# A change to a kernel

A Trainium2 kernel in Tile for eight cores. Each change is traced through the code before it is run; then its result is given, and at the end why.

## The inputs

From the reference program:

~~~python
kernel_name = 'mk_xattn_ffn_d1_seqx_r8_baec4b'
~~~

The reference program's inputs, by name, type and shape, before any split over the cores:

~~~text
x: bfloat16 [4, 256, 128]
ctx_1024: bfloat16 [4, 1601, 128]
L0_xattn_Wq: bfloat16 [128, 128]
L0_xattn_bq: bfloat16 [128]
L0_xattn_Wk: bfloat16 [128, 128]
L0_xattn_bk: bfloat16 [128]
L0_xattn_Wv: bfloat16 [128, 128]
L0_xattn_bv: bfloat16 [128]
L0_xattn_Wo: bfloat16 [128, 128]
L0_xattn_bo: bfloat16 [128]
L0_ffn_Wr: bfloat16 [8, 128]
L0_ffn_W1: bfloat16 [8, 128, 512]
L0_ffn_b1: bfloat16 [8, 512]
L0_ffn_Wo: bfloat16 [512, 128]
L0_ffn_bo: bfloat16 [128]
L0_ffn_gamma: bfloat16 [128]
L0_ffn_beta: bfloat16 [128]
~~~

## The kernel

This version passes the check below.

~~~python
from contextlib import ExitStack
from concourse import mybir
from concourse.masks import make_identity
A = mybir.AluOpType
AF = mybir.ActivationFunctionType
X = mybir.AxisListType.X
BF = mybir.dt.bfloat16
F32 = mybir.dt.float32
U32 = mybir.dt.uint32
NK = 1601
NC = 13
NKP = NC * 128
H = 16
TGT = 801.0
NCOUNT = 6
NG = 4
GS = 4
STAGGER = 0.75
def _method(g, p, i):
    if i == 3 and 1 <= p <= 3:
        return "A"
    if i < 2 and 1 <= p <= 4:
        return "M"
    return "D"
def input_shard_spec():
    return {
        "x": (("core_a", "core_b"), "hbm", None),
        "ctx_1024": (("core_a", "core_b"), None, None),
    }
def kernel(tc, ins, outs):
    nc = tc.nc
    with (
        ExitStack() as ES,
        tc.sbuf_pool(name="cst", bufs=1) as C,
        tc.sbuf_pool(name="work", bufs=1) as W,
        tc.sbuf_pool(name="rot", bufs=3) as R,
    ):
        zer = C.tile([128, 512], BF, name="zer")
        nc.vector.memset(zer[:], 0.0)
        ctx = C.tile([128, NC, 128], BF, name="ctx")
        nc.vector.memset(ctx[:, 12, :], 0.0)
        cin = ins["ctx_1024"][0]
        nc.sync.dma_start(out=ctx[:, 0:12, :], in_=cin[0:1536, :].rearrange("(p c) d -> p c d", c=12))
        xt = C.tile([128, 128], BF, name="xt")
        nc.scalar.dma_start(out=xt[:], in_=ins["x"][0])
        nc.sync.dma_start(out=ctx[0:65, 12, :], in_=cin[1536:1601, :])
        wraw = C.tile([128, 4, 128], BF, name="wraw")
        wnames = ["L0_xattn_Wk", "L0_xattn_Wq", "L0_xattn_Wv", "L0_xattn_Wo"]
        nc.scalar.dma_start(out=wraw[:, 0, :], in_=ins[wnames[0]][:, :])
        nc.sync.dma_start(out=wraw[:, 1, :], in_=ins[wnames[1]][:, :])
        bq = C.tile([128, 1], BF, name="bq")
        nc.sync.dma_start(out=bq[:], in_=ins["L0_xattn_bq"][:].rearrange("(p o) -> p o", o=1))
        nc.sync.dma_start(out=wraw[:, 2, :], in_=ins[wnames[2]][:, :])
        nc.sync.dma_start(out=wraw[:, 3, :], in_=ins[wnames[3]][:, :])
        wr = C.tile([8, 128], BF, name="wr")
        nc.sync.dma_start(out=wr[:], in_=ins["L0_ffn_Wr"][:, :])
        bcs = C.tile([128, 3, 128], BF, name="bcs")
        for i, n in enumerate(["L0_xattn_bv", "L0_ffn_gamma", "L0_ffn_beta"]):
            nc.sync.dma_start(out=bcs[:, i, :], in_=ins[n][:].rearrange("(o d) -> o d", o=1).broadcast_to([128, 128]))
        brow = C.tile([1, 2, 128], BF, name="brow")
        nc.sync.dma_start(out=brow[:, 0, :], in_=ins["L0_xattn_bo"][:].rearrange("(o d) -> o d", o=1))
        nc.sync.dma_start(out=brow[:, 1, :], in_=ins["L0_ffn_bo"][:].rearrange("(o d) -> o d", o=1))
        bcol = C.tile([128, 1], BF, name="bcol")
        nc.sync.dma_start(out=bcol[:], in_=ins["L0_xattn_bo"][:].rearrange("(p o) -> p o", o=1))
        b1 = C.tile([8, 512], BF, name="b1")
        nc.sync.dma_start(out=b1[:], in_=ins["L0_ffn_b1"][:, :])
        w1 = C.tile([128, 8, 512], BF, name="w1")
        nc.sync.dma_start(out=w1[:], in_=ins["L0_ffn_W1"].rearrange("e d i -> d e i"))
        wo2 = C.tile([128, 4, 128], BF, name="wo2")
        nc.sync.dma_start(out=wo2[:], in_=ins["L0_ffn_Wo"].rearrange("(c p) d -> p c d", p=128))
        idb = C.tile([128, 128], BF, name="idb")
        make_identity(nc, idb[:])
        hmf = C.tile([128, 16], F32, name="hmf")
        nc.gpsimd.memset(hmf[:], 1.0)
        nc.gpsimd.affine_select(out=hmf[:], in_=hmf[:], compare_op=A.is_ge, fill=0.0, base=0,
                                pattern=[[-8, 16]], channel_multiplier=1)
        nc.gpsimd.affine_select(out=hmf[:], in_=hmf[:], compare_op=A.is_ge, fill=0.0, base=7,
                                pattern=[[8, 16]], channel_multiplier=-1)
        mhalf = C.tile([128, 1], F32, name="mhalf")
        nc.vector.memset(mhalf[:], -0.5)
        mone = C.tile([128, 1], F32, name="mone")
        nc.vector.memset(mone[:], -1.0)
        ones = C.tile([128, 128], BF, name="ones")
        nc.vector.memset(ones[:], 1.0)
        hmb = C.tile([128, 16], BF, name="hmb")
        nc.vector.tensor_copy(hmb[:], hmf[:])
        negi = C.tile([128, 128], BF, name="negi")
        def layernorm_stats(src, eps, nm):
            st = W.tile([128, 6], F32, name=nm + "s")
            ag = W.tile([128, 2], F32, name=nm + "a")
            rs = W.tile([128, 1], F32, name=nm + "r")
            nc.vector.bn_stats(out=st[:], in_=src)
            nc.vector.bn_aggr(out=ag[:], in_=st[:])
            nc.vector.tensor_scalar(rs[:], ag[:, 1:2], eps, None, op0=A.add)
            nc.gpsimd.tensor_tensor(rs[:], rs[:], mhalf[:], op=A.pow)
            return ag, rs
        cT = C.tile([128, NKP], BF, name="cT")
        kT = C.tile([128, NKP], BF, name="kT")
        nc.vector.memset(kT[:, NK:NKP], 0.0)
        wT = C.tile([128, 4, 128], BF, name="wT")
        wkT, wqT, wvT, woT = (wT[:, i, :] for i in range(4))
        qT = W.tile([128, 128], BF, name="qT")
        qz = W.tile([128, 16, 128], BF, name="qz")
        kmean = W.tile([128, 1], F32, name="kmean")
        def head_mask(g, eng):
            eng.tensor_tensor(
                qz[:, 4 * g:4 * g + 4, :],
                qT[:].rearrange("p (o q) -> p o q", o=1).broadcast_to([128, 4, 128]),
                hmb[:, 4 * g:4 * g + 4].rearrange("p (h o) -> p h o", o=1).broadcast_to([128, 4, 128]), op=A.mult)
        with tc.psum_pool(name="pro", bufs=1) as PP:
            warm = PP.tile([128, 512], F32, name="warm")
            for i in range(7):
                nc.tensor.matmul(warm[:], zer[:, 0:128], zer[:], start=True, stop=True)
            mps = PP.tile([128, 512], F32, name="mps")
            for c in range(NC):
                nc.tensor.matmul(mps[:, 0:1], ctx[:, c, :], ones[:, 0:1], start=c == 0, stop=c == NC - 1)
            cps = [PP.tile([128, 1024], BF, name=f"cps{j}") for j in range(2)]
            for c in range(NC):
                nc.tensor.transpose(cps[c // 8][:, (c % 8) * 128:(c % 8 + 1) * 128], ctx[:, c, :], idb[:])
            wps = warm[:].bitcast(BF)
            nc.tensor.transpose(wps[:, 0:128], wraw[:, 0, :], idb[:])
            nc.vector.tensor_copy(wkT, wps[:, 0:128])
            nc.scalar.copy(cT[:, 0:512], cps[0][:, 0:512])
            nc.vector.tensor_copy(cT[:, 512:1024], cps[0][:, 512:1024])
            nc.scalar.copy(cT[:, 1024:1664], cps[1][:, 0:640])
            sums = W.tile([128, 1], F32, name="sums")
            nc.vector.tensor_copy(sums[:], mps[:, 0:1])
            mhl = W.tile([128, 2], BF, name="mhl")
            nc.vector.tensor_scalar(mhl[:, 0:1], sums[:], 1.0 / NK, None, op0=A.mult)
            nc.vector.scalar_tensor_tensor(mhl[:, 1:2], sums[:], 1.0 / NK, mhl[:, 0:1], op0=A.mult, op1=A.subtract)
            nc.tensor.matmul(mps[:, 2:4], wkT, mhl[:], start=True, stop=True)
            nkm = W.tile([128, 1], F32, name="nkm")
            nc.vector.tensor_reduce(kmean[:], mps[:, 2:4], axis=X, op=A.add)
            nc.vector.tensor_scalar(nkm[:], kmean[:], -1.0, None, op0=A.mult)
            ag, rs = layernorm_stats(xt[:], 1e-5, "l1")
            xn = W.tile([128, 128], BF, name="xn")
            nc.vector.tensor_scalar(xn[:], xt[:], ag[:, 0:1], rs[:, 0:1], op0=A.subtract, op1=A.mult)
            qps = PP.tile([128, 512], F32, name="qps")
            qpb = qps[:].bitcast(BF)
            nc.tensor.transpose(qpb[:, 0:128], wraw[:, 1, :], idb[:])
            nc.vector.tensor_copy(wqT, qpb[:, 0:128])
            nc.tensor.transpose(qpb[:, 128:256], xn[:], idb[:])
            xnT = W.tile([128, 128], BF, name="xnT")
            nc.vector.tensor_copy(xnT[:], qpb[:, 128:256])
            nc.tensor.matmul(qps[:, 256:384], wqT, xnT[:], start=True, stop=True)
            bqf = W.tile([128, 1], F32, name="bqf")
            nc.vector.tensor_copy(bqf[:], bq[:])
            nc.vector.tensor_scalar(qT[:], qps[:, 256:384], bqf[:, 0:1], 8.0 ** -0.5, op0=A.add, op1=A.mult)
            head_mask(0, nc.vector)
            for j, (lo, hi) in enumerate([(0, 512), (512, 1024), (1024, 1536), (1536, NK)]):
                kps = PP.tile([128, 512], F32, tag="kps", name="kps", bufs=3)
                nc.tensor.matmul(kps[:, 0:hi - lo], wkT, cT[:, lo:hi], start=True, stop=True)
                if j % 2 == 0:
                    nc.scalar.activation(kT[:, lo:hi], kps[:, 0:hi - lo], AF.Identity, bias=nkm[:, 0:1])
                else:
                    nc.vector.tensor_scalar(kT[:, lo:hi], kps[:, 0:hi - lo], kmean[:, 0:1], None, op0=A.subtract)
            for i in (2, 3):
                nc.tensor.transpose(wps[:, i * 128:(i + 1) * 128], wraw[:, i, :], idb[:])
            nc.vector.tensor_copy(wT[:, 2:4, :], wps[:, 256:512].rearrange("p (a b) -> p a b", a=2))
        PB = tc.psum_pool(name="big", bufs=3, reuse_waits="tile")
        PM = tc.psum_pool(name="misc", bufs=1, reuse_waits="tile")
        PB, PM = ES.enter_context(PB), ES.enter_context(PM)
        nc.vector.tensor_scalar(negi[:], idb[:], -1.0e30, None, op0=A.mult)
        y = C.tile([128, H, NK + 1], BF, name="y")
        negmask = [C.tile([128, NKP], BF, name=f"nm{i}") for i in range(4)]
        for m in negmask:
            nc.gpsimd.memset(m[:, NK:NKP], 0.0)
        def scores(g):
            for i in range(GS):
                h = g * GS + i
                for j in range(2):
                    lo, hi = (0, 1024) if j == 0 else (1024, NK)
                    yps = PB.tile([128, 1024], F32, tag="big", name="yps")
                    for a in range(lo, hi, 512):
                        b = min(hi, a + 512)
                        nc.tensor.matmul(yps[:, a - lo:b - lo], qz[:, h, :], kT[:, a:b], start=True, stop=True)
                    if g == 0 and j == 1:
                        nc.vector.tensor_copy(y[:, h, lo:hi], yps[:, 0:hi - lo])
                    else:
                        nc.scalar.copy(y[:, h, lo:hi], yps[:, 0:hi - lo])
        scores(0)
        head_mask(1, nc.vector)
        head_mask(2, nc.gpsimd)
        head_mask(3, nc.gpsimd)
        gps = PM.tile([128, 512], F32, tag="m", name="gps")
        for c in range(NC):
            nc.tensor.matmul(gps[:, 0:128], ctx[:, c, :], ctx[:, c, :], start=c == 0, stop=c == NC - 1)
        gram = W.tile([128, 128], BF, name="gram")
        nc.vector.tensor_scalar(gram[:], gps[:, 0:128], 1.0 / NK, None, op0=A.mult)
        t1p = PM.tile([128, 512], F32, tag="m", name="t1p")
        nc.tensor.matmul(t1p[:, 0:128], gram[:], wkT, start=True, stop=True)
        t1 = W.tile([128, 128], BF, name="t1")
        nc.vector.tensor_copy(t1[:], t1p[:, 0:128])
        cvp = PM.tile([128, 512], F32, tag="m", name="cvp")
        nc.tensor.matmul(cvp[:, 0:128], wkT, t1[:], start=True, stop=True)
        cvb = W.tile([128, 128], BF, name="cvb")
        nc.vector.tensor_tensor(cvb[:].rearrange("p (h d) -> p h d", d=8),
                                cvp[:, 0:128].rearrange("p (h d) -> p h d", d=8),
                                hmf[:].rearrange("p (h o) -> p h o", o=1).broadcast_to([128, 16, 8]), op=A.mult)
        qcp = PM.tile([128, 512], F32, tag="m", name="qcp")
        nc.tensor.matmul(qcp[:, 0:128], cvb[:], qT[:], start=True, stop=True)
        prod = W.tile([128, 128], BF, name="prod")
        nc.vector.tensor_tensor(prod[:], qcp[:, 0:128], qT[:], op=A.mult)
        s2p = PM.tile([128, 512], F32, tag="m", name="s2p")
        nc.tensor.matmul(s2p[:, 0:16], prod[:], hmb[:], start=True, stop=True)
        kmz = W.tile([128, 16], BF, name="kmz")
        nc.vector.tensor_scalar(kmz[:], hmf[:], kmean[:, 0:1], None, op0=A.mult)
        nc.tensor.matmul(s2p[:, 16:32], qT[:], kmz[:], start=True, stop=True)
        half = C.tile([128, 1], F32, name="half")
        nc.vector.memset(half[:], 0.5)
        sg = W.tile([128, 16], F32, name="sg")
        mu = W.tile([128, 16], F32, name="mu")
        nc.vector.tensor_copy(mu[:], s2p[:, 16:32])
        nc.vector.tensor_tensor(sg[:], mu[:], mu[:], op=A.mult)
        nc.vector.tensor_tensor(sg[:], s2p[:, 0:16], sg[:], op=A.subtract)
        nc.vector.tensor_scalar(sg[:], sg[:], 1e-30, None, op0=A.max)
        nc.gpsimd.tensor_tensor(sg[:], sg[:], half[:].broadcast_to([128, 16]), op=A.pow)
        vx = C.tile([128, NC, 16, 9], BF, name="vx")
        def values():
            nc.gpsimd.memset(vx[:, :, :, 8:9], 1.0)
            nc.gpsimd.memset(vx[64:128, 12, :, 8:9], 0.0)
            nc.gpsimd.memset(vx[64:65, 12, :, 8:9], 1.0)
            for j in range(2):
                n = 8 if j == 0 else 5
                vps = PB.tile([128, 1024], F32, tag="big", name="vps")
                for c in range(n):
                    cc = j * 8 + c
                    nc.tensor.matmul(vps[:, c * 128:(c + 1) * 128], cT[:, cc * 128:(cc + 1) * 128], wvT, start=True, stop=True)
                nc.scalar.copy(vx[:, j * 8:j * 8 + n, :, 0:8],
                               vps[:, 0:n * 128].rearrange("p (c h d) -> p c h d", c=n, h=16))
        iota = C.tile([128, 8], F32, name="iota")
        wom = W.tile([128, 8], BF, name="wom")
        lx = W.tile([128, 8], F32, name="lx")
        def router_prep():
            for e in range(8):
                nc.gpsimd.memset(iota[:, e:e + 1], float(e))
            idf = C.tile([128, 128], F32, name="idf")
            nc.gpsimd.tensor_scalar(idf[:], idb[:], 1.0, None, op0=A.mult)
            wrm = W.tile([8, 1], F32, name="wrm")
            nc.vector.tensor_reduce(wrm[:], wr[:], axis=X, op=A.add)
            nc.vector.tensor_scalar(wrm[:], wrm[:], 1.0 / 128, None, op0=A.mult)
            wrc = W.tile([8, 128], F32, name="wrc")
            nc.vector.tensor_scalar(wrc[:], wr[:], wrm[:, 0:1], None, op0=A.subtract)
            wrp = PM.tile([128, 512], F32, tag="m", name="wrp")
            nc.tensor.transpose(wrp[:, 0:8], wrc[:], idf[0:8, 0:8])
            wrT = W.tile([128, 8], F32, name="wrT")
            nc.vector.tensor_copy(wrT[:], wrp[:, 0:8])
            wof = W.tile([128, 128], F32, name="wof")
            nc.gpsimd.tensor_scalar(wof[:], wraw[:, 3, :], 1.0, None, op0=A.mult)
            womp = PM.tile([128, 512], F32, tag="m", name="womp")
            nc.tensor.matmul(womp[:, 0:8], wof[:], wrT[:], start=True, stop=True)
            nc.vector.tensor_copy(wom[:], womp[:, 0:8])
            xf = W.tile([128, 128], F32, name="xf")
            nc.gpsimd.tensor_scalar(xf[:], xt[:], 1.0, None, op0=A.mult)
            xtp = PM.tile([128, 512], F32, tag="m", name="xtp")
            nc.tensor.transpose(xtp[:, 0:128], xf[:], idf[:])
            xbT = W.tile([128, 128], F32, name="xbT")
            bcf = W.tile([128, 1], F32, name="bcf")
            nc.vector.tensor_copy(bcf[:], bcol[:])
            nc.vector.tensor_scalar(xbT[:], xtp[:, 0:128], bcf[:, 0:1], None, op0=A.add)
            lxp = PM.tile([128, 512], F32, tag="m", name="lxp")
            nc.tensor.matmul(lxp[:, 0:8], xbT[:], wrT[:], start=True, stop=True)
            nc.vector.tensor_copy(lx[:], lxp[:, 0:8])
        ops_ = PM.tile([128, 512], F32, tag="o", name="ops_")
        nc.tensor.matmul(ops_[:, 0:144], zer[:, 0:128], zer[:, 0:144], start=True, stop=False)
        st = []
        for g in range(NG):
            h0 = g * GS
            sl = W.tile([128, 2, 2, GS], F32, name=f"sl{g}")
            te = W.tile([128, 2, GS], F32, name=f"te{g}")
            nc.gpsimd.memset(te[:, 0, :], 0.0)
            nc.gpsimd.memset(sl[:, 0, 1, :], TGT + 0.39894 * NK)
            nc.gpsimd.memset(sl[:, 1, 1, :], TGT - 0.39894 * NK)
            nc.gpsimd.tensor_scalar(sl[:, 0, 0, :], sg[:, h0:h0 + GS], 1.0, None, op0=A.mult)
            nc.gpsimd.tensor_scalar(sl[:, 1, 0, :], sg[:, h0:h0 + GS], -1.0, None, op0=A.mult)
            st.append(dict(sl=sl, te=te,
                           mk=W.tile([128, 3, GS], F32, name=f"mk{g}"),
                           xx=W.tile([128, 2, 2, GS], F32, name=f"xx{g}"),
                           yy=W.tile([128, 2, 2, GS], F32, name=f"yy{g}"),
                           d=W.tile([128, 2, GS], F32, name=f"d{g}"),
                           u=W.tile([128, GS], F32, name=f"u{g}")))
        def finish(h):
            for j in range(2):
                n = 7 if j == 0 else 6
                fps = PB.tile([128, 1024], F32, tag="big", name="fps")
                for c in range(n):
                    cc = j * 7 + c
                    nc.tensor.matmul(fps[:, c * 128:(c + 1) * 128], kT[:, cc * 128:(cc + 1) * 128],
                                     qz[:, h, :], start=True, stop=False)
                    nc.tensor.matmul(fps[:, c * 128:(c + 1) * 128],
                                     negmask[h % 4][:, cc * 128:(cc + 1) * 128],
                                     negi[:], start=False, stop=True)
                pt = R.tile([128, 7, 128], BF, name="pt")
                nc.scalar.activation(pt[:, 0:n, :], fps[:, 0:n * 128].rearrange("p (c q) -> p c q", c=n), AF.Exp)
                for c in range(n):
                    cc = j * 7 + c
                    nc.tensor.matmul(ops_[:, h * 9:h * 9 + 9], pt[:, c, :], vx[:, cc, h, :],
                                     start=False, stop=False, skip_group_check=True)
        def count(g, p):
            te = st[g]["te"]
            ms = [i for i in range(GS) if _method(g, p, i) == "M"]
            if ms:
                acc = PM.tile([128, 512], F32, tag="m", name="acc")
            for k, i in enumerate(ms):
                mm = R.tile([128, NK], BF, name="mm", bufs=4)
                nc.vector.tensor_scalar(mm[:], y[:, g * GS + i, 0:NK], te[:, 0, i:i + 1], None, op0=A.is_lt)
                for c in range(26):
                    w = min(64, NK - c * 64)
                    nc.tensor.matmul(acc[:, k * 64:k * 64 + w], idb[:], mm[:, c * 64:c * 64 + w],
                                     start=c == 0, stop=c == 25)
            for i in range(GS):
                h = g * GS + i
                m = _method(g, p, i)
                if m == "A":
                    du = R.tile([128, NK], BF, name="adump", bufs=2)
                    sa = R.tile([128, 1], F32, name="sa")
                    nc.scalar.activation(du[:], y[:, h, 0:NK], AF.Sign, scale=-1.0, bias=te[:, 0, i:i + 1],
                                         accum_out=sa[:])
                    nc.gpsimd.tensor_scalar(te[:, 1, i:i + 1], sa[:], 0.5, 0.5 * NK, op0=A.mult, op1=A.add)
                elif m == "D":
                    du = R.tile([128, NK], BF, name="dump")
                    nc.vector.tensor_scalar(du[:], y[:, h, 0:NK], te[:, 0, i:i + 1], 0.0, op0=A.is_lt, op1=A.add,
                                            accum_out=te[:, 1, i:i + 1])
            if ms:
                nc.vector.tensor_reduce(te[:, 1, ms[0]:ms[-1] + 1],
                                        acc[:, 0:64 * len(ms)].rearrange("p (k w) -> p k w", w=64), axis=X, op=A.add)
        def update(g, last):
            s_ = st[g]
            sl, te, mk, xx, yy, d, u = (s_[k] for k in ("sl", "te", "mk", "xx", "yy", "d", "u"))
            v = nc.gpsimd
            b2 = lambda ap: ap.rearrange("p (k o) g -> p k o g", o=1).broadcast_to([128, 2, 2, GS])
            cb = te[:, 1:2, :].broadcast_to([128, 2, GS])
            v.tensor_scalar(mk[:, 0:3:2, :], cb, TGT, None, op0=A.is_ge)
            v.tensor_scalar(mk[:, 1, :], te[:, 1, :], TGT, None, op0=A.is_lt)
            v.tensor_tensor(xx[:], te[:].rearrange("p (o k) g -> p o k g", o=1).broadcast_to([128, 2, 2, GS]),
                            b2(mk[:, 0:2, :]), op=A.mult)
            v.tensor_tensor(yy[:], sl[:], b2(mk[:, 1:3, :]), op=A.mult)
            v.tensor_tensor(sl[:], xx[:], yy[:], op=A.add)
            if last:
                v.tensor_tensor(u[:], sl[:, 0, 1, :], sl[:, 1, 1, :], op=A.add)
                v.tensor_scalar(mk[:, 0, :], u[:], 2 * TGT, None, op0=A.is_le)
                v.tensor_scalar(mk[:, 1, :], u[:], 2 * TGT, None, op0=A.is_gt)
                v.tensor_tensor(xx[:], sl[:], b2(mk[:, 0:2, :]), op=A.mult)
                v.tensor_tensor(te[:], xx[:, 0], xx[:, 1], op=A.add)
            else:
                v.tensor_tensor(d[:], sl[:, 0], sl[:, 1], op=A.subtract)
                v.tensor_tensor(d[:, 1, :], d[:, 1, :], mone[:].broadcast_to([128, GS]), op=A.pow)
                v.tensor_scalar(u[:], sl[:, 1, 1, :], -TGT, None, op0=A.add)
                v.tensor_tensor(u[:], u[:], d[:, 0, :], op=A.mult)
                v.tensor_tensor(u[:], u[:], d[:, 1, :], op=A.mult)
                v.tensor_tensor(te[:, 0, :], sl[:, 1, 0, :], u[:], op=A.subtract)
        events = []
        for g in range(NG):
            if g:
                events.append((g * STAGGER - 1.0, g, -1))
            for p in range(NCOUNT + 1):
                events.append((p + g * STAGGER, g, p))
        for n, (_, g, p) in enumerate(sorted(events)):
            if p < 0:
                scores(g)
            elif p < NCOUNT:
                count(g, p)
                update(g, p == NCOUNT - 1)
            else:
                for i in range(GS):
                    h = g * GS + i
                    nc.vector.tensor_scalar(negmask[h % 4][:, 0:NK], y[:, h, 0:NK], st[g]["te"][:, 0, i:i + 1], None,
                                            op0=A.is_lt)
                    finish(h)
            if g == NG - 1 and p < 0:
                values()
                router_prep()
        nc.tensor.matmul(ops_[:, 0:144], zer[:, 0:128], zer[:, 0:144], start=False, stop=True)
        o3 = ops_[:, 0:144].rearrange("p (h e) -> p h e", e=9)
        rden = W.tile([128, 16, 1], F32, name="rden")
        nc.vector.reciprocal(rden[:], o3[:, :, 8:9])
        on = W.tile([128, 16, 8], F32, name="on")
        nc.vector.tensor_tensor(on[:], o3[:, :, 0:8], rden[:].broadcast_to([128, 16, 8]), op=A.mult)
        ob = W.tile([128, 128], BF, name="ob")
        nc.vector.tensor_tensor(ob[:], on[:].rearrange("p h d -> p (h d)"), bcs[:, 0, :], op=A.add)
        otp = PM.tile([128, 512], F32, tag="m", name="otp")
        otb = otp[:].bitcast(BF)[:, 0:128]
        nc.tensor.transpose(otb, ob[:], idb[:])
        oT = W.tile([128, 128], BF, name="oT")
        nc.vector.tensor_copy(oT[:], otb)
        aps = PM.tile([128, 512], F32, tag="m", name="aps")
        nc.tensor.matmul(aps[:, 0:128], oT[:], woT, start=True, stop=False)
        nc.tensor.matmul(aps[:, 0:128], ones[0:1, :], brow[:, 0, :], start=False, stop=True)
        lgp = PB.tile([128, 1024], F32, tag="big", name="lgp")
        nc.tensor.matmul(lgp[:, 0:8], oT[:], wom[:], start=True, stop=True)
        x2 = W.tile([128, 128], F32, name="x2")
        nc.vector.tensor_tensor(x2[:], aps[:, 0:128], xt[:], op=A.add)
        lg = W.tile([128, 8], F32, name="lg")
        nc.vector.tensor_tensor(lg[:], lgp[:, 0:8], lx[:], op=A.add)
        mx = W.tile([128, 8], F32, name="mx")
        nc.vector.max(out=mx[:], in_=lg[:])
        ix = W.tile([128, 8], U32, name="ix")
        nc.vector.max_index(out=ix[:], in_max=mx[:], in_values=lg[:])
        oh = W.tile([128, 8], BF, name="oh")
        nc.vector.tensor_scalar(oh[:], iota[:], ix[:, 0:1], None, op0=A.is_equal)
        ohp = PB.tile([128, 1024], F32, tag="big", name="ohp")
        for e in range(8):
            nc.tensor.matmul(ohp[:, e * 128:(e + 1) * 128], oh[:, e:e + 1].broadcast_to([128, 128]), idb[:],
                             start=True, stop=True)
        o8p = PM.tile([128, 512], F32, tag="m", name="o8p")
        o8b = o8p[:].bitcast(BF)[0:8, 0:128]
        nc.tensor.transpose(o8b, oh[:], idb[:])
        ohT = W.tile([8, 128], BF, name="ohT")
        nc.scalar.copy(ohT[:], o8b)
        ag2, rs2 = layernorm_stats(x2[:], 1e-5, "l2")
        hb = W.tile([128, 128], BF, name="hb")
        nc.vector.tensor_scalar(hb[:], x2[:], ag2[:, 0:1], rs2[:, 0:1], op0=A.subtract, op1=A.mult)
        hf = W.tile([128, 128], F32, name="hf")
        nc.gpsimd.tensor_scalar(hf[:], x2[:], ag2[:, 0:1], rs2[:, 0:1], op0=A.subtract, op1=A.mult)
        htp = PB.tile([128, 1024], BF, tag="big", name="htp")
        nc.tensor.transpose(htp[:, 0:128], hb[:], idb[:])
        hT = W.tile([128, 1, 128], BF, name="hT")
        nc.vector.tensor_copy(hT[:, 0, :], htp[:, 0:128])
        hm = W.tile([128, 8, 128], BF, name="hm")
        for j in range(2):
            nc.vector.tensor_tensor(hm[:, 4 * j:4 * j + 4, :],
                                    ohp[:, j * 512:(j + 1) * 512].rearrange("p (e q) -> p e q", e=4),
                                    hT[:].broadcast_to([128, 4, 128]), op=A.mult)
        ips = PM.tile([128, 512], F32, tag="m", name="ips")
        for c in range(4):
            for e in range(8):
                nc.tensor.matmul(ips[:, c * 128:(c + 1) * 128], w1[:, e, c * 128:(c + 1) * 128], hm[:, e, :],
                                 start=e == 0, stop=False)
            nc.tensor.matmul(ips[:, c * 128:(c + 1) * 128], b1[:, c * 128:(c + 1) * 128], ohT[:], start=False, stop=True)
        gl = W.tile([128, 4, 128], BF, name="gl")
        nc.scalar.activation(gl[:], ips[:].rearrange("p (c q) -> p c q", c=4), AF.Gelu)
        yps2 = PM.tile([128, 512], F32, tag="m", name="yps2")
        nc.tensor.matmul(yps2[:, 0:128], ones[0:1, :], brow[:, 1, :], start=True, stop=False)
        for c in range(4):
            nc.tensor.matmul(yps2[:, 0:128], gl[:, c, :], wo2[:, c, :], start=False, stop=c == 3)
        yf = W.tile([128, 128], F32, name="yf")
        nc.vector.tensor_tensor(yf[:], yps2[:, 0:128], hf[:], op=A.add)
        xb = W.tile([128, 128], F32, name="xb")
        nc.gpsimd.tensor_tensor(xb[:], x2[:], bcs[:, 2, :], op=A.add)
        ag3, rs3 = layernorm_stats(yf[:], 1e-12, "l3")
        z = W.tile([128, 128], F32, name="z")
        nc.vector.scalar_tensor_tensor(z[:], yf[:], ag3[:, 0:1], bcs[:, 1, :], op0=A.subtract, op1=A.mult)
        mine = W.tile([128, 128], BF, name="mine")
        nc.vector.scalar_tensor_tensor(mine[:], z[:], rs3[:, 0:1], xb[:], op0=A.mult, op1=A.add)
        every = W.tile([128, 8, 128], BF, name="every")
        with tc.collective(replica_groups=[list(range(8))], shared_outs=[every[:]], sems=1) as cc:
            (recv,) = cc.sems
            cc.remote_dma_broadcast_einops(every[:], mine[:], remote_sem=recv, repeat="R p f -> S p R f")
            cc.wait_inc(recv, 16, acquire=[every[:]])
        nc.sync.dma_start(out=outs[0].rearrange("b s d -> (b s) d").rearrange("(r p) d -> p r d", p=128), in_=every[:])
~~~

## The check

Each version is built for the chip and then run in the instruction-level simulator with its race detector on. The run must end, and the outputs must be finite and agree with the reference within bounds. A version can fail by a data race, a semaphore race, a deadlock, NaN or inf, wrong values, a read of memory that it has not written, or a refusal by the build. The simulator fills memory that was never written with NaN and refuses most reads of bytes that still belong to an earlier tile. Tile gives a tile its slot at its first write; tiles of one tag take their slots in the order in which the code first writes them, while other ready work may be reordered; a deadlock over slots is found when the kernel is built.

## Change 1, to the kernel above

~~~diff
--- before.py
+++ after.py
@@ -13,15 +13,10 @@
 H = 16
 TGT = 801.0
 NCOUNT = 6
-NG = 4
-GS = 4
-STAGGER = 0.75
-def _method(g, p, i):
-    if i == 3 and 1 <= p <= 3:
-        return "A"
-    if i < 2 and 1 <= p <= 4:
-        return "M"
-    return "D"
+GROUPS = [(0, 5), (5, 6), (11, 5)]
+STAGGER = 1.0
+ON_ACT = [[0, 0, 1, 2, 2, 1], [0, 1, 2, 2, 1, 0], [0, 1, 2, 1, 1, 0]]
+ON_PE = [[0, 2, 2, 2, 2, 2], [2, 2, 2, 2, 2, 2], [2, 2, 2, 2, 2, 2]]
 def input_shard_spec():
     return {
         "x": (("core_a", "core_b"), "hbm", None),
@@ -166,8 +161,7 @@
         for m in negmask:
             nc.gpsimd.memset(m[:, NK:NKP], 0.0)
         def scores(g):
-            for i in range(GS):
-                h = g * GS + i
+            for h in range(GROUPS[g][0], sum(GROUPS[g])):
                 for j in range(2):
                     lo, hi = (0, 1024) if j == 0 else (1024, NK)
                     yps = PB.tile([128, 1024], F32, tag="big", name="yps")
@@ -178,8 +172,8 @@
                         nc.vector.tensor_copy(y[:, h, lo:hi], yps[:, 0:hi - lo])
                     else:
                         nc.scalar.copy(y[:, h, lo:hi], yps[:, 0:hi - lo])
+        head_mask(1, nc.vector)
         scores(0)
-        head_mask(1, nc.vector)
         head_mask(2, nc.gpsimd)
         head_mask(3, nc.gpsimd)
         gps = PM.tile([128, 512], F32, tag="m", name="gps")
@@ -264,21 +258,16 @@
         ops_ = PM.tile([128, 512], F32, tag="o", name="ops_")
         nc.tensor.matmul(ops_[:, 0:144], zer[:, 0:128], zer[:, 0:144], start=True, stop=False)
         st = []
-        for g in range(NG):
-            h0 = g * GS
-            sl = W.tile([128, 2, 2, GS], F32, name=f"sl{g}")
-            te = W.tile([128, 2, GS], F32, name=f"te{g}")
+        for h0, n in GROUPS:
+            br = [W.tile([128, 2, n], F32, name=f"br{h0}_{k}") for k in range(3)]
+            lo, hi, te = br
             nc.gpsimd.memset(te[:, 0, :], 0.0)
-            nc.gpsimd.memset(sl[:, 0, 1, :], TGT + 0.39894 * NK)
-            nc.gpsimd.memset(sl[:, 1, 1, :], TGT - 0.39894 * NK)
-            nc.gpsimd.tensor_scalar(sl[:, 0, 0, :], sg[:, h0:h0 + GS], 1.0, None, op0=A.mult)
-            nc.gpsimd.tensor_scalar(sl[:, 1, 0, :], sg[:, h0:h0 + GS], -1.0, None, op0=A.mult)
-            st.append(dict(sl=sl, te=te,
-                           mk=W.tile([128, 3, GS], F32, name=f"mk{g}"),
-                           xx=W.tile([128, 2, 2, GS], F32, name=f"xx{g}"),
-                           yy=W.tile([128, 2, 2, GS], F32, name=f"yy{g}"),
-                           d=W.tile([128, 2, GS], F32, name=f"d{g}"),
-                           u=W.tile([128, GS], F32, name=f"u{g}")))
+            nc.gpsimd.memset(lo[:, 1, :], TGT - 0.39894 * NK)
+            nc.gpsimd.memset(hi[:, 1, :], TGT + 0.39894 * NK)
+            nc.gpsimd.tensor_scalar(lo[:, 0, :], sg[:, h0:h0 + n], -1.0, None, op0=A.mult)
+            nc.gpsimd.tensor_scalar(hi[:, 0, :], sg[:, h0:h0 + n], 1.0, None, op0=A.mult)
+            st.append(dict(lo=lo, hi=hi, te=te, d=W.tile([128, 2, n], F32, name=f"d{h0}"),
+                           pm=W.tile([128, n], U32, name=f"pm{h0}")))
         def finish(h):
             for j in range(2):
                 n = 7 if j == 0 else 6
@@ -298,78 +287,70 @@
                                      start=False, stop=False, skip_group_check=True)
         def count(g, p):
             te = st[g]["te"]
-            ms = [i for i in range(GS) if _method(g, p, i) == "M"]
-            if ms:
+            h0, n = GROUPS[g]
+            na, nm = ON_ACT[g][p], ON_PE[g][p]
+            if na:
+                sa = R.tile([128, 2], F32, name="sa")
+                for k in range(na):
+                    i = n - na + k
+                    du = R.tile([128, NK], BF, name="adump", bufs=2)
+                    nc.scalar.activation(du[:], y[:, h0 + i, 0:NK], AF.Sign, scale=-1.0, bias=te[:, 0, i:i + 1],
+                                         accum_out=sa[:, k:k + 1])
+            if nm:
                 acc = PM.tile([128, 512], F32, tag="m", name="acc")
-            for k, i in enumerate(ms):
-                mm = R.tile([128, NK], BF, name="mm", bufs=4)
-                nc.vector.tensor_scalar(mm[:], y[:, g * GS + i, 0:NK], te[:, 0, i:i + 1], None, op0=A.is_lt)
-                for c in range(26):
-                    w = min(64, NK - c * 64)
-                    nc.tensor.matmul(acc[:, k * 64:k * 64 + w], idb[:], mm[:, c * 64:c * 64 + w],
-                                     start=c == 0, stop=c == 25)
-            for i in range(GS):
-                h = g * GS + i
-                m = _method(g, p, i)
-                if m == "A":
-                    du = R.tile([128, NK], BF, name="adump", bufs=2)
-                    sa = R.tile([128, 1], F32, name="sa")
-                    nc.scalar.activation(du[:], y[:, h, 0:NK], AF.Sign, scale=-1.0, bias=te[:, 0, i:i + 1],
-                                         accum_out=sa[:])
-                    nc.gpsimd.tensor_scalar(te[:, 1, i:i + 1], sa[:], 0.5, 0.5 * NK, op0=A.mult, op1=A.add)
-                elif m == "D":
-                    du = R.tile([128, NK], BF, name="dump")
-                    nc.vector.tensor_scalar(du[:], y[:, h, 0:NK], te[:, 0, i:i + 1], 0.0, op0=A.is_lt, op1=A.add,
-                                            accum_out=te[:, 1, i:i + 1])
-            if ms:
-                nc.vector.tensor_reduce(te[:, 1, ms[0]:ms[-1] + 1],
-                                        acc[:, 0:64 * len(ms)].rearrange("p (k w) -> p k w", w=64), axis=X, op=A.add)
+                for i in range(nm):
+                    mm = R.tile([128, NK], BF, name="mm", bufs=4)
+                    nc.vector.tensor_scalar(mm[:], y[:, h0 + i, 0:NK], te[:, 0, i:i + 1], None, op0=A.is_lt)
+                    for c in range(26):
+                        w = min(64, NK - c * 64)
+                        nc.tensor.matmul(acc[:, i * 64:i * 64 + w], idb[:], mm[:, c * 64:c * 64 + w],
+                                         start=c == 0, stop=c == 25)
+            for i in range(nm, n - na):
+                du = R.tile([128, NK], BF, name="dump")
+                nc.vector.tensor_scalar(du[:], y[:, h0 + i, 0:NK], te[:, 0, i:i + 1], 0.0, op0=A.is_lt, op1=A.add,
+                                        accum_out=te[:, 1, i:i + 1])
+            if nm:
+                nc.vector.tensor_reduce(te[:, 1, 0:nm], acc[:, 0:64 * nm].rearrange("p (k w) -> p k w", w=64),
+                                        axis=X, op=A.add)
+            if na:
+                nc.vector.tensor_scalar(te[:, 1, n - na:n], sa[:, 0:na], 0.5, 0.5 * NK, op0=A.mult, op1=A.add)
         def update(g, last):
             s_ = st[g]
-            sl, te, mk, xx, yy, d, u = (s_[k] for k in ("sl", "te", "mk", "xx", "yy", "d", "u"))
-            v = nc.gpsimd
-            b2 = lambda ap: ap.rearrange("p (k o) g -> p k o g", o=1).broadcast_to([128, 2, 2, GS])
-            cb = te[:, 1:2, :].broadcast_to([128, 2, GS])
-            v.tensor_scalar(mk[:, 0:3:2, :], cb, TGT, None, op0=A.is_ge)
-            v.tensor_scalar(mk[:, 1, :], te[:, 1, :], TGT, None, op0=A.is_lt)
-            v.tensor_tensor(xx[:], te[:].rearrange("p (o k) g -> p o k g", o=1).broadcast_to([128, 2, 2, GS]),
-                            b2(mk[:, 0:2, :]), op=A.mult)
-            v.tensor_tensor(yy[:], sl[:], b2(mk[:, 1:3, :]), op=A.mult)
-            v.tensor_tensor(sl[:], xx[:], yy[:], op=A.add)
+            n = GROUPS[g][1]
+            lo, hi, te, d, pm = (s_[k] for k in ("lo", "hi", "te", "d", "pm"))
+            pmb = pm[:].rearrange("p (o g) -> p o g", o=1).broadcast_to([128, 2, n])
+            v = nc.vector
+            v.tensor_scalar(pm[:], te[:, 1, :], TGT, None, op0=A.is_ge)
+            v.copy_predicated(hi[:], pmb, te[:])
+            v.copy_predicated(te[:], pmb, lo[:])
+            lo, te = te, lo
             if last:
-                v.tensor_tensor(u[:], sl[:, 0, 1, :], sl[:, 1, 1, :], op=A.add)
-                v.tensor_scalar(mk[:, 0, :], u[:], 2 * TGT, None, op0=A.is_le)
-                v.tensor_scalar(mk[:, 1, :], u[:], 2 * TGT, None, op0=A.is_gt)
-                v.tensor_tensor(xx[:], sl[:], b2(mk[:, 0:2, :]), op=A.mult)
-                v.tensor_tensor(te[:], xx[:, 0], xx[:, 1], op=A.add)
+                v.tensor_tensor(d[:, 0, :], hi[:, 1, :], lo[:, 1, :], op=A.add)
+                v.tensor_scalar(pm[:], d[:, 0, :], 2 * TGT, None, op0=A.is_gt)
+                v.copy_predicated(hi[:], pmb, lo[:])
+                te = hi
             else:
-                v.tensor_tensor(d[:], sl[:, 0], sl[:, 1], op=A.subtract)
-                v.tensor_tensor(d[:, 1, :], d[:, 1, :], mone[:].broadcast_to([128, GS]), op=A.pow)
-                v.tensor_scalar(u[:], sl[:, 1, 1, :], -TGT, None, op0=A.add)
-                v.tensor_tensor(u[:], u[:], d[:, 0, :], op=A.mult)
-                v.tensor_tensor(u[:], u[:], d[:, 1, :], op=A.mult)
-                v.tensor_tensor(te[:, 0, :], sl[:, 1, 0, :], u[:], op=A.subtract)
-        events = []
-        for g in range(NG):
-            if g:
-                events.append((g * STAGGER - 1.0, g, -1))
-            for p in range(NCOUNT + 1):
-                events.append((p + g * STAGGER, g, p))
-        for n, (_, g, p) in enumerate(sorted(events)):
-            if p < 0:
-                scores(g)
-            elif p < NCOUNT:
+                v.tensor_tensor(d[:], hi[:], lo[:], op=A.subtract)
+                v.reciprocal(d[:, 1, :], d[:, 1, :])
+                v.scalar_tensor_tensor(d[:, 0, :], lo[:, 1, :], TGT, d[:, 0, :], op0=A.subtract, op1=A.mult)
+                v.tensor_tensor(d[:, 0, :], d[:, 0, :], d[:, 1, :], op=A.mult)
+                v.tensor_tensor(te[:, 0, :], lo[:, 0, :], d[:, 0, :], op=A.subtract)
+            s_["lo"], s_["te"] = lo, te
+        for g in range(1, len(GROUPS)):
+            scores(g)
+        values()
+        router_prep()
+        events = sorted((p + g * STAGGER, g, p) for g in range(len(GROUPS)) for p in range(NCOUNT + 1))
+        for _, g, p in events:
+            if p < NCOUNT:
                 count(g, p)
                 update(g, p == NCOUNT - 1)
-            else:
-                for i in range(GS):
-                    h = g * GS + i
-                    nc.vector.tensor_scalar(negmask[h % 4][:, 0:NK], y[:, h, 0:NK], st[g]["te"][:, 0, i:i + 1], None,
-                                            op0=A.is_lt)
-                    finish(h)
-            if g == NG - 1 and p < 0:
-                values()
-                router_prep()
+                continue
+            for i in range(GROUPS[g][1]):
+                h = GROUPS[g][0] + i
+                nc.vector.tensor_scalar(negmask[h % 4][:, 0:NK], y[:, h, 0:NK], st[g]["te"][:, 0, i:i + 1], None,
+                                        op0=A.is_lt)
+                finish(h)
         nc.tensor.matmul(ops_[:, 0:144], zer[:, 0:128], zer[:, 0:144], start=False, stop=True)
         o3 = ops_[:, 0:144].rearrange("p (h e) -> p h e", e=9)
         rden = W.tile([128, 16, 1], F32, name="rden")
~~~

### Trace

1. Hunks in order.
   - Constants: `GROUPS = [(0, 5), (5, 6), (11, 5)]`, `STAGGER = 1.0`, and the tables `ON_ACT`, `ON_PE` replace `NG`, `GS`, `_method`.
   - `scores(g)`: loops h over the group; touches `qz`, `kT`, `y`, PSUM tag "big".
   - `head_mask(1, nc.vector)` moves before `scores(0)`; touches `qz` heads 4 to 7.
   - Search state: three tiles `br{h0}_{k}` of [128, 2, n], plus `d{h0}` and the U32 tile `pm{h0}`.
   - `count`: `sa` becomes [128, 2]; `acc` (tag "m"), `mm`, `adump`, `dump` are reused; the Sign conversion moves to VectorE.
   - `update`: moves to VectorE, with `copy_predicated` and a swap of `lo` and `te`.
   - Driver: all `scores`, then `values()`, `router_prep()`, then the sorted events.

2. Heads. `range(GROUPS[g][0], sum(GROUPS[g]))` gives 0..4, 5..10 and 11..15, so all 16 heads are covered once. Does `scores(0)` read `qz[:, 4, :]` unwritten? Head 4 lies in `qz[:, 4:8, :]`, written by `head_mask(1, nc.vector)`, now one line earlier. Its inputs `qT` and `hmb` are written in or before the prologue. Heads 8 to 15 are masked on GpSimd before `scores(1)` in program order. The move is what makes the group of five sound.

3. "big" slots. Three buffers of 4 KiB are 6 banks; "m" and "o" take one each, 8 in all, unchanged. `scores` makes two `yps` per head: 10, 12 and 10 tiles. Each is written by at most two matmuls of 512 columns and then evacuated by one copy before the next tile in program order. `values()` adds two `vps`, evacuated at once. The `fps` tiles come later and are each read by Exp before the next first write. Of these tiles, none has its release behind a later one's first write, so slot order makes no cycle among them.

4. Tag "m" has one buffer. The sequence is gps, t1p, cvp, qcp, s2p, then wrp, womp, xtp, lxp, then one `acc` per count with `nm`, then otp, aps, o8p, ips, yps2. Is `s2p` finished with before `wrp`? Its last readers are the `mu` copy and the `sg` subtraction, both earlier. `ops_` uses tag "o" alone and opens before the events, as its finishing matmuls need. `lxp` is read into `lx` before the first `acc`.

5. Column coverage in `count`, by hand.
   - g=0, p=0: na=0, nm=0, n=5; the loop `range(0, 5)` fills all five `te[:, 1, i:i + 1]`.
   - g=0, p=3: na=2, nm=2; i=0,1 on PE, `range(2, 3)` does i=2, ACT does i=3,4.
   - g=1, p=2: n=6, na=2, nm=2; DVE does 2,3; ACT 4,5.
   - g=2, p=5: na=0, nm=2; DVE does 2,3,4.
   Every nm+na is at most 4, below n, so no overlap and no gap. `sa[:, 0:na]` reads only columns that were written: with na=1, only column 0.

6. `acc`. For i=0 columns 0:64 accumulate over 26 matmuls; the first covers 64 columns and the last is 1601-1600 = 1 wide. For i=1 `start=c == 0` clears the bank's bits. Could that damage i=0? The Trainium skill's PSUM page says only bits are cleared, not data, and group i=0 has already ended; nothing adds to columns 0:64 afterwards. The reduce reads `acc[:, 0:128]`, all written. Sums of 0/1 stay exact.

7. Slots in R. `mm` has four buffers, at most two used per count; `adump` two and at most two per count; `sa` three. All are read or dead within the same count. VectorE's last instruction in `count` waits on ACT's Sign, which waits only on `te[:, 0]` from an earlier `update` or memset and on `adump`'s earlier release. Program order is a valid order for every engine, so a deadlock has no edge to close on.

8. State tiles. `te[:, 0, :]` is memset to 0; row 1 is filled by the count before any read. `lo` and `hi` have both rows set by GpSimd, with `sg[:, 11:16]` for the last group inside 16. Bracket counts start at 801 ± 638.7, the same values as before, low at -sg and high at +sg.

9. `update`, first trip. `pm` = count >= 801. `copy_predicated(hi[:], pmb, te[:])` moves both rows of the probe into `hi` where true. `copy_predicated(te[:], pmb, lo[:])` then makes `te` the new low: the old `lo` where true, the probe elsewhere. Does the swap lose data? `hi` took the probe before `te` was overwritten; after `lo, te = te, lo` the old low buffer is free and only serves as the new probe. `s_["lo"], s_["te"] = lo, te` stores it, and `count` fetches `st[g]["te"]` afresh. Row 1 of the new probe is rewritten by the next count at all n columns before `pm` reads it.

10. Operand forms. `pmb` is [128, 2, n] with a zero step in the middle, U32; out and data are F32 of the same shape, all from partition 0, which avoids the start-partition refusal the Trainium skill gives for `CopyPredicated` on its VectorE page. `tensor_scalar` with a comparison writes 0 or 1 to U32, nonzero where true. `scalar_tensor_tensor` has an immediate scalar and output equal to `in1`, element on element. The skill does not say more of `copy_predicated`'s mask forms; the argument order is taken as out, mask, data.

11. Division. Can `v.reciprocal(d[:, 1, :], d[:, 1, :])` see zero? Kept invariant: `lo` count < 801 and `hi` count >= 801, initially 162 and 1440, so the difference is positive, half counts from Sign ties included. The probe is lo.t - (lo.c - 801)(hi.t - lo.t)/(hi.c - lo.c), the former formula.

12. Last trip, p=5. `d[:, 0, :]` = hi.c + lo.c; where above 1602, `lo` is copied into `hi`, else `hi` stays. That is the old choice. `te = hi` is stored, so `st[g]["te"][:, 0, i:i + 1]` in the mask is the chosen threshold. Other heads' probes lie in other tiles.

13. Events and hazards. (6,0,6) runs before (6,1,5) and (6,2,4); finishes follow each group's sixth update. `negmask[h % 4]` is rewritten for h+4 after `finish(h)`'s matmuls, a tracked reuse. ACT reads `te[:, 0]` while VectorE writes `te[:, 1]`: disjoint bytes. The next VectorE write of the buffer ACT read follows the `sa` read. `mone` remains written and unread, which is harmless. Loop names `lo`, `hi`, `n` are local inside the functions that use them. SBUF grows by nothing of note.

14. Weighing: the riskiest new access is the swapped `te` buffer read as count and mask; it is closed by `s_["lo"], s_["te"] = lo, te` and the complete column coverage of step 5. Remaining doubt is the builder's acceptance of the broadcast U32 mask. The forecast is a pass.

Verdict before the run: it passes the check (chance of passing: 85 in 100).

### Result

The version passed the check.

## Why change 1 passed

A near version read memory that it had not written, or went out of bounds:

~~~text
concourse.bass_interp.WorkerFailure: Worker process crashed during simulation: 1 (exit code 1), 2 (exit code 1), 3 (exit code 1), 4 (exit code 1), 5 (exit code 1), 6 (exit code 1), 7 (exit code 1), 8 (exit code 1)
Worker 1 raised RuntimeError: Attempt to read data for sbuf tensor qz_158 (id: 29) accessed memory that's uninitialized
(The other workers' errors are in this exception's `raised`, and on stderr.)
~~~

From that version to this one:

~~~diff
--- before.py
+++ after.py
@@ -173,6 +173,6 @@
                     else:
                         nc.scalar.copy(y[:, h, lo:hi], yps[:, 0:hi - lo])
+        head_mask(1, nc.vector)
         scores(0)
-        head_mask(1, nc.vector)
         head_mask(2, nc.gpsimd)
         head_mask(3, nc.gpsimd)
~~~

The widened first group is the weak spot. `GROUPS = [(0, 5), (5, 6), (11, 5)]` makes `scores(0)` run `range(GROUPS[g][0], sum(GROUPS[g]))`, heads 0 to 4, and its matmul reads `qz[:, h, :]`. The prologue's `head_mask(0, nc.vector)` writes only heads 0 to 3, through `qz[:, 4 * g:4 * g + 4, :]`. Head 4 belongs to `head_mask(1, nc.vector)`, which this version places before `scores(0)`. Tile derives dependencies from the order in which the code issues accesses, so the read of head 4 waits for that write.

The near version differs only in having that call after `scores(0)`. Its message says that `qz_158` "accessed memory that's uninitialized". No head index is printed, but head 4 is the only part of `qz` that `scores(0)` reads beyond the prologue's mask. A later write cannot feed an earlier read.

The kernel before the change kept the late call safely, because `GS = 4` confined `scores(0)` to heads 0 to 3. Groups 1 and 2 read heads 5 to 15, whose masks are all issued before `scores(1)`.

The rule is the check's own: memory never written holds NaN, and a matmul's read of it, as of `qz` here, fails.

The trace in hindsight. The forecast was right. Step 2 decided it: it asked whether `scores(0)` reads `qz[:, 4, :]` unwritten and closed this with the moved `head_mask(1, nc.vector)`.

Step 7 is false in "which waits only on `te[:, 0]` from an earlier `update` or memset and on `adump`'s earlier release". Sign also reads `y[:, h0 + i, 0:NK]`, written by `nc.scalar.copy` and, for group 0's upper half, `nc.vector.tensor_copy`, and it needs a slot for `sa`. Those are earlier in program order, so its conclusion stands.

Step 12 is false in "Other heads' probes lie in other tiles". The heads of one group share its state tiles, such as the [128, 2, n] `te`, one column each, and only other groups have other tiles. The mask reads its own column `i:i + 1`, so the conclusion stands.

The result settles step 10's doubt for build and simulator: the broadcast U32 mask and the argument order of `copy_predicated` work. On a chip they are not run.

To carry over. When a change regroups the heads that a loop covers, check that every slice the first group now reads is written by a call issued before it, as head 4 of `qz` is here.
